# A change to a kernel

A Trainium2 kernel in raw Bass. Each change is traced through the code before it is run; then its result is given, and at the end why.

## The inputs

From the reference program:

~~~python
kernel_name = 'mk_prb_d4_jaxref_r8_6595e9'
~~~

The reference program's inputs, by name, type and shape:

~~~text
L0_attn_z: float32 [8, 256, 128]
L0_attn_wq: float32 [128, 64]
L0_attn_wk: float32 [128, 64]
L0_attn_wv: float32 [128, 64]
L0_attn_fcq_w: float32 [64, 1024]
L0_attn_fcq_b: float32 [1024]
L0_attn_fck_w: float32 [64, 1024]
L0_attn_fck_b: float32 [1024]
L0_attn_fcv_w: float32 [64, 1024]
L0_attn_fcv_b: float32 [1024]
L0_attn_fco_w: float32 [1024, 128]
L0_attn_fco_b: float32 [128]
L0_ffn_ln_g: float32 [128]
L0_ffn_ln_b: float32 [128]
L0_ffn_w_qkv_l: float32 [128, 1536]
L0_ffn_w_out_l: float32 [512, 128]
L0_ffn_null_q: float32 [128]
L0_ffn_rt_q: float32 [1, 128]
L0_ffn_rt_kv: float32 [1, 128]
L0_ffn_rms_g: float32 [128]
L0_ffn_w_q_h: float32 [128, 512]
L0_ffn_w_kv_h: float32 [128, 8, 128]
L0_ffn_null_kv: float32 [2, 8, 64]
L0_ffn_w_out_h: float32 [512, 128]
L1_attn_Wq: float32 [256, 128]
L1_attn_Wk: float32 [256, 128]
L1_attn_Wv: float32 [1024, 128]
L1_attn_Wk_enc: float32 [256, 128]
L1_attn_Wv_enc: float32 [1024, 128]
L1_attn_Wout: float32 [128, 1024]
L1_ffn_w_router: float32 [8, 128]
L1_ffn_w1: float32 [8, 128, 176]
L1_ffn_w2: float32 [8, 176, 128]
L1_ffn_w3: float32 [8, 128, 176]
L2_attn_w_qkv: float32 [384, 128]
L2_attn_w_proj: float32 [128, 128]
L2_attn_b_proj: float32 [128]
L2_ffn_Wr: float32 [128, 8]
L2_ffn_W1: float32 [8, 128, 512]
L2_ffn_W2: float32 [8, 512, 128]
L3_attn_W_in: float32 [512, 128]
L3_attn_conv_w: float32 [256, 1, 4]
L3_attn_conv_b: float32 [256]
L3_attn_W_x: float32 [33, 256]
L3_attn_A_log: float32 [256, 16]
L3_attn_D_param: float32 [256]
L3_attn_W_dt: float32 [256, 1]
L3_attn_b_dt: float32 [256]
L3_attn_W_out: float32 [128, 256]
L3_ffn_qweights: int32 [6, 128, 128]
L3_ffn_scales: float32 [6, 128, 8]
L3_ffn_biases: float32 [6, 128]
L3_ffn_lora_a: float32 [6, 32, 128]
L3_ffn_lora_b: float32 [6, 128, 32]
L3_ffn_ln_gamma: float32 [3, 128]
L3_ffn_ln_beta: float32 [3, 128]
~~~

## The kernel

This version passes the check below. Parts that the changes do not touch are left out, as marked.

~~~python
from contextlib import ExitStack, contextmanager
import numpy as np
import concourse.bass as bass
from concourse import mybir
F32 = mybir.dt.float32
I32 = mybir.dt.int32
BF16 = mybir.dt.bfloat16
ALU = mybir.AluOpType
ACT = mybir.ActivationFunctionType
AXX = mybir.AxisListType.X
BATCH, SEQ, DIM = 8, 256, 128
P = 128
TOKENS = BATCH * SEQ
TILES = TOKENS // P
SUB = SEQ // P
CHUNK = 512
CHUNKS = TOKENS // CHUNK
# ... lines 18 to 35 left out
L3_DC = L3_IN // P
L3_R, L3_GROUP, L3_LIN = 32, 16, 6
PARTS, PART_ROWS = 3, 32
SPREAD_K = PARTS * PART_ROWS
# ... lines 40 to 50 left out
class Steps:
    def __init__(self, engine, sem):
        self.engine, self.sem, self.n = engine, sem, 0
    def add(self, instruction):
        instruction.then_inc(self.sem, 1)
        self.n += 1
        return self.n
    def wait(self):
        self.engine.wait_ge(self.sem, self.n)
def bank(k, i):
    return k.psum[i]
def layer_norm_stage(nc, k, loads=(), first=None):
    with signals(nc, "x_loaded", "weights_loaded", "dve_step", "moments_ready", "rstd_ready", "tile_normed", "group_turned", "group_saved") as s:
        with nc.Block() as block:
# ... lines 65 to 74 left out
            def _(dve):
                step = Steps(dve, s.dve_step)
# ... lines 77 to 88 left out
                for t in range(TILES):
                    nc.vector.tensor_scalar(k.xn[:, t, :], k.x[:, t, :], k.moments[:, t, 0:1], k.rstd[:, t:t + 1],
                                            ALU.subtract, ALU.mult).then_inc(s.tile_normed, 1)
            @block.tensor
            def _(pe):
                if first is not None:
                    pe.wait_ge(s.x_loaded, 32)
                for g in range(CHUNKS):
# ... lines 97 to 103 left out
            def _(act):
                act.wait_ge(s.moments_ready, 1)
                nc.scalar.activation(k.rstd[:, :], k.rstd[:, :], ACT.Sqrt).then_inc(s.rstd_ready, 1)
                for g in range(CHUNKS):
                    act.wait_ge(s.group_turned, g + 1)
                    nc.scalar.activation(k.xnT[:, CHUNK * g:CHUNK * (g + 1)], bank(k, g % 2)[:, :], ACT.Copy).then_inc(s.group_saved, 1)
def layer0_prepare_stage(nc, k, w):
    with signals(nc, "dve_step", "moments_ready", "factors_ready", "light_normed", "rms_normed", "turned", "saved", "logits_made", "logits_saved", "route_dve", "route_act",
                 "fused_made", "fused_saved", "nullw_made", "act_step", "pool_step") as s:
        with nc.Block() as block:
            @block.vector
            def _(dve):
                step = Steps(dve, s.dve_step)
# ... lines 117 to 132 left out
                for t in range(TILES):
                    if t >= 8:
                        dve.wait_ge(s.turned, (t - 8) // CT + 1)
                    nc.vector.tensor_scalar(k.norm8[:, t % 8, :], k.xn[:, t, :], k.moments[:, t, 0:1], k.rstd[:, t:t + 1],
                                            ALU.subtract, ALU.mult).then_inc(s.light_normed, 1)
# ... lines 138 to 155 left out
            def _(act):
# ... lines 157 to 159 left out
                for g in range(2 * CHUNKS):
                    light = g < CHUNKS
                    act.wait_ge(s.turned, g + 1)
                    dst = (w.xlT if light else w.xrT)[:, CHUNK * (g % CHUNKS):CHUNK * (g % CHUNKS + 1)]
                    if light:
                        ins = nc.scalar.activation(dst, bank(k, g % 2)[:, :], ACT.Identity, scale=w.cols[:, 0:1], bias=w.cols[:, 1:2])
                    else:
                        ins = nc.scalar.activation(dst, bank(k, g % 2)[:, :], ACT.Copy, scale=w.cols[:, 2:3])
                    ins.then_inc(s.saved, 1)
                for i in range(6):
                    act.wait_ge(s.fused_made, i + 1)
                    nc.scalar.activation(w.fused[:, i // 2, CHUNK * (i % 2):CHUNK * (i % 2 + 1)], bank(k, 2 + i % 2)[:, :], ACT.Copy)\
                        .then_inc(s.fused_saved, 1)
                act.wait_ge(s.nullw_made, 1)
                act.wait_ge(s.pool_step, 2)
                nc.scalar.activation(w.null_out[0:8, :], bank(k, 4)[0:8, 0:P], ACT.Copy).then_inc(s.act_step, 1)
                nc.scalar.activation(w.qbias[:, :], w.qbias[:, :], ACT.Copy, scale=HD ** -0.5).then_inc(s.act_step, 1)
# ... lines 177 to 183 left out
            def _(pool):
                nc.gpsimd.memset(w.null_out[:, :], 0.0).then_inc(s.pool_step, 1)
                nc.gpsimd.memset(k.null_probsT[:, :], 0.0).then_inc(s.pool_step, 1)
                nc.gpsimd.memset(k.keys[:, :, :], 0.0).then_inc(s.pool_step, 1)
            @block.tensor
            def _(pe):
                for g in range(2 * CHUNKS):
                    light = g < CHUNKS
                    if light:
                        pe.wait_ge(s.light_normed, CT * (g + 1))
                    else:
                        pe.wait_ge(s.rms_normed, CT * (g - CHUNKS + 1))
# ... lines 196 to 212 left out
def descend_dve_first(nc, k):
    return nc.vector.tensor_scalar(k.route_arg[:, :], k.logits[:, :], k.neg_a[:, :], k.floor_m[:, :], ALU.min, ALU.subtract)
def descend_dve_a(nc, k):
    return nc.vector.tensor_scalar(k.neg_a[:, :], k.route_log[:, :], k.floor_m[:, :], k.logk[:, :], ALU.add, ALU.subtract)
# ... lines 217 to 222 left out
    before, at = [], [[] for _ in range(SEQS * HEADS + 6)]
# ... lines 224 to 245 left out
def softmax_attention_stage(nc, k, b, c):
# ... lines 247 to 252 left out
    before, at = attention_jobs(c.kind)
# ... lines 254 to 275 left out
    with signals(nc, "x_copied", "job_made", "query_saved", "act_saved_job", "dve_saved_job", "head_keys", "scores_ready",
                 "masked_ready", "negmax_ready", "probs_ready", "recip_ready", "probs_normed", "turned", "dve_turned", "act_turned",
                 "values_weighed", "out_saved", "null_scores", "null_taken", "null_args", "null_exps", "null_weights", "weights_picked",
                 "route_dve", "route_act", "act_step", "dve_step") as s:
# ... lines 280 to 283 left out
        with nc.Block() as block:
# ... lines 285 to 407 left out
            def _(act):
                def do(job):
# ... lines 410 to 414 left out
                    elif saver(job) == "act":
                        wait_made(act, job)
                        if what == "values":
                            act.wait_ge(s.weights_picked, 1)
                            ins = nc.scalar.activation(k.values[:, q % 2, i // 2, CHUNK:2 * CHUNK], jb[:, :], ACT.Copy, scale=k.route_b[:, 2, SUB * q + i // 2:SUB * q + i // 2 + 1])
                        elif what == "null_probs":
                            ins = nc.scalar.activation(k.null_probsT[0:8, :], jb[0:8, 0:SEQ], ACT.Copy)
                        elif ffn:
                            ins = nc.scalar.activation(k.yT[:, :, :].rearrange("p g n -> p (g n)"), jb[:, :], ACT.Copy)
# ... lines 424 to 438 left out
                def save_out(o):
                    act.wait_ge(s.values_weighed, per_out * (o + 1))
                    nc.scalar.activation(k.outT[:, o // outs % 2, o % outs, :], k.psum[OB[o % 2]][:, 0:SEQ], ACT.Copy).then_inc(s.out_saved, 1)
                def save_turned(g):
# ... lines 443 to 445 left out
                    nc.scalar.activation(k.probsT[:, g % 3, :, :].rearrange("p a n -> p (a n)"), k.psum[TB[g % 2]][:, :], ACT.Copy)\
# ... lines 447 to 467 left out
            def _(dve):
                step = Steps(dve, s.dve_step)
# ... lines 470 to 488 left out
                def do(job):
# ... lines 490 to 494 left out
                    if what == "pair":
                        dve.wait_ge(s.query_saved, PAIRS * q + i + 1)
                        for j in range(2):
                            rows = slice(HD * j, HD * (j + 1))
# ... lines 499 to 598 left out
def route_stage(nc, k, w):
    with signals(nc, "dve_step", "scored", "exped", "weighted", "sent", "spread", "turned", "cols_saved") as s:
        with nc.Block() as block:
            @block.vector
            def _(dve):
                step = Steps(dve, s.dve_step)
                step.add(nc.vector.tensor_scalar(k.logits[:, :], k.logits[:, :], k.neg_a[:, :], 0.0, ALU.subtract, ALU.min))
# ... lines 606 to 616 left out
                for b in range(BATCH):
                    for t in range(SUB):
                        mine = k.route_cols[:, 0, t, b:b + 1]
                        i = SUB * b + t
                        if n >= 2:
                            dve.wait_ge(s.dve_step, step.n - 2)
# ... lines 623 to 659 left out
def taylor_attention_stage(nc, k, b, w):
# ... lines 661 to 664 left out
    with signals(nc, "x_copied", "proj_made", "query_saved", "keys_saved", "values_made", "act_values", "dve_values", "enc_made",
                 "head_query", "scores_ready", "squared", "kernel_ready", "weighed", "dve_step", "out_saved", "y_made", "y_saved",
                 "y_turned", "x_added") as s:
        with nc.Block() as block:
# ... lines 669 to 676 left out
            def _(pe):
# ... lines 678 to 708 left out
                def weigh(h):
# ... lines 710 to 713 left out
                    rows = slice(HD * (h % 2), HD * (h % 2 + 1))
                    ob = k.psum[OB[o % 2]]
                    A, E = w.kernel[:, h % ABUF, :], w.kernel_enc[:, h % ABUF, :]
# ... lines 717 to 736 left out
            def _(act):
                act.wait_ge(s.proj_made, 1)
                nc.scalar.activation(k.queryT[:, 0:2, :].rearrange("p c n -> p (c n)"), k.psum[6][:, :], ACT.Copy).then_inc(s.query_saved, 1)
                for i in range(2):
                    act.wait_ge(s.values_made, i + 1)
                    nc.scalar.activation(k.values[:, 0, 0, CHUNK * i:CHUNK * (i + 1)], k.psum[i][:, :], ACT.Copy).then_inc(s.act_values, 1)
                for i in range(2):
                    act.wait_ge(s.enc_made, i + 1)
                    nc.scalar.activation(w.v_enc[0:L1_ENC, CHUNK * i:CHUNK * (i + 1)], k.psum[(3, 6)[i]][0:L1_ENC, :], ACT.Copy)\
# ... lines 746 to 755 left out
                nc.scalar.activation(k.yT[:, 0, :], k.psum[6][:, 0:SEQ], ACT.Copy).then_inc(s.y_saved, 1)
            @block.vector
            def _(dve):
                step = Steps(dve, s.dve_step)
# ... lines 760 to 773 left out
                for h in range(HEADS + LAG + 1):
                    if h < HEADS:
                        dve.wait_ge(s.squared, 2 * (h + 1))
                        A, E = w.kernel[:, h % ABUF, :], w.kernel_enc[0:L1_ENC, h % ABUF, :]
# ... lines 778 to 785 left out
def gate_stage(nc, k, w_router, renormalise, zeros=(), picks=None):
    E = 8
    with signals(nc, "logits_made", "centred", "exped", "dve_step", "gated", "turned", "saved", "picks_made", "pool_step") as s:
        with nc.Block() as block:
            @block.gpsimd
            def _(pool):
                nc.gpsimd.memset(k.gate_split[:, :, :, :], 0.0).then_inc(s.pool_step, 1)
# ... lines 793 to 797 left out
            def _(pe):
# ... lines 799 to 802 left out
                for g in range(CHUNKS):
                    for j in range(CT):
                        last = nc.tensor.transpose(k.psum[1 + g][0:SPREAD_K, P * j:P * (j + 1)],
# ... lines 806 to 808 left out
            def _(act):
                act.wait_ge(s.centred, 1)
                nc.scalar.activation(k.gate[:, :, :], k.gate[:, :, :], ACT.Exp).then_inc(s.exped, 1)
                for g in range(CHUNKS):
                    act.wait_ge(s.turned, g + 1)
                    nc.scalar.activation(k.row_parts[:, CHUNK * g:CHUNK * (g + 1)], k.psum[1 + g][0:SPREAD_K, :], ACT.Copy).then_inc(s.saved, 1)
            @block.vector
            def _(dve):
                step = Steps(dve, s.dve_step)
# ... lines 818 to 823 left out
                nc.vector.tensor_tensor(k.gate[:, :, :], logits, per_tile, ALU.subtract).then_inc(s.centred, 1)
# ... lines 825 to 853 left out
                dve.wait_ge(s.pool_step, 1)
                for i in range(PARTS):
                    part = k.gate_split[:, :, i, 0:E]
                    step.add(nc.vector.tensor_copy(k.gate_rounded[:, :, :], k.gate[:, :, :]))
                    step.wait()
                    last = nc.vector.tensor_copy(part, k.gate_rounded[:, :, :])
                    if i < PARTS - 1:
                        step.add(nc.vector.tensor_tensor(k.gate[:, :, :], k.gate[:, :, :], k.gate_rounded[:, :, :], ALU.subtract))
# ... lines 862 to 866 left out
        last = nc.tensor.transpose(k.psum[7][:, P * j:P * (j + 1)], k.y_chunk[:, P * j:P * (j + 1)], k.ident[:, :])
# ... lines 868 to 872 left out
def swiglu_experts_stage(nc, k, c, w):
    HB = 3
    with signals(nc, "up_ready", "silu_ready", "product_ready", "hidden_ready", "down_done", "y_made", "y_saved", "y_turned", "x_added") as s:
        with nc.Block() as block:
            @block.tensor
            def _(pe):
                xs, gs = k.xnT[:, bass.ds(c * CHUNK, CHUNK)], k.row_parts[:, bass.ds(c * CHUNK, CHUNK)]
                for i in range(L1_HC + 1):
                    if i < L1_HC:
                        if i >= 2:
                            pe.wait_ge(s.hidden_ready, i - 1)
                        cols = slice(P * i, P * (i + 1))
                        nc.tensor.matmul(k.psum[i % 2][:, :], w.w1[:, cols], xs, start=True, stop=True)
                        nc.tensor.matmul(k.psum[2 + i % 2][:, :], w.w3[:, cols], xs, start=True, stop=True)
                        nc.tensor.matmul(k.psum[4 + i % 2][:, :], w.expert_of[:, cols], gs, start=True, stop=True).then_inc(s.up_ready, 1)
                    if i >= 1:
                        pe.wait_ge(s.hidden_ready, i)
                        last = nc.tensor.matmul(k.psum[6][:, :], w.w2[:, i - 1, :], w.hidden[:, (i - 1) % HB, :], start=(i == 1),
                                                stop=(i == L1_HC))
                        last.then_inc(s.down_done, 1)
                finish_chunk_pe(nc, k, pe, s)
            @block.scalar
            def _(act):
                for i in range(L1_HC):
                    act.wait_ge(s.up_ready, i + 1)
                    if i >= 2:
                        act.wait_ge(s.product_ready, i - 1)
                    nc.scalar.activation(w.silu[:, i % 2, :], k.psum[i % 2][:, :], ACT.Silu).then_inc(s.silu_ready, 1)
                act.wait_ge(s.down_done, L1_HC)
                nc.scalar.activation(k.y_chunk[:, :], k.psum[6][:, :], ACT.Copy).then_inc(s.y_saved, 1)
            @block.vector
            def _(dve):
                for i in range(L1_HC):
                    dve.wait_ge(s.silu_ready, i + 1)
                    if i >= HB:
                        dve.wait_ge(s.down_done, i - HB + 1)
                    hid = w.hidden[:, i % HB, :]
                    nc.vector.tensor_tensor(hid, w.silu[:, i % 2, :], k.psum[2 + i % 2][:, :], ALU.mult).then_inc(s.product_ready, 1)
                    dve.wait_ge(s.product_ready, i + 1)
                    nc.vector.tensor_tensor(hid, hid, k.psum[4 + i % 2][:, :], ALU.mult).then_inc(s.hidden_ready, 1)
                finish_chunk_dve(nc, k, dve, s, c)
def relu_experts_stage(nc, k, c, w):
    HB, UB, STEPS = 3, 4, L2_E * L2_FC
    with signals(nc, "gate_made", "gate_saved", "up_ready", "hidden_ready", "down_done", "y_saved", "y_turned", "x_added") as s:
        with nc.Block() as block:
            @block.tensor
            def _(pe):
                xs, gs = k.xnT[:, bass.ds(c * CHUNK, CHUNK)], k.row_parts[:, bass.ds(c * CHUNK, CHUNK)]
                def spread(e):
                    if e >= 2:
                        pe.wait_ge(s.gate_saved, e - 1)
                    nc.tensor.matmul(k.psum[4 + e % 2][:, :], k.pick_row[0:SPREAD_K, e:e + 1].to_broadcast([SPREAD_K, P]), gs, start=True, stop=True)\
                        .then_inc(s.gate_made, 1)
                spread(0)
                for i in range(STEPS + 2):
                    if i < STEPS:
                        if i % L2_FC == 0 and i // L2_FC + 1 < L2_E:
                            spread(i // L2_FC + 1)
                        if i >= UB:
                            pe.wait_ge(s.hidden_ready, i - UB + 1)
                        nc.tensor.matmul(k.psum[i % UB][:, :], w.w1[:, P * i:P * (i + 1)], xs, start=True, stop=True).then_inc(s.up_ready, 1)
                    if i >= 2:
                        j = i - 2
                        pe.wait_ge(s.hidden_ready, j + 1)
                        nc.tensor.matmul(k.psum[6][:, :], w.w2[:, j, :], w.hidden[:, j % HB, :], start=(j == 0), stop=(j == STEPS - 1))\
                            .then_inc(s.down_done, 1)
                finish_chunk_pe(nc, k, pe, s)
            @block.scalar
            def _(act):
                for e in range(L2_E):
                    act.wait_ge(s.gate_made, e + 1)
                    if e >= 2:
                        act.wait_ge(s.hidden_ready, L2_FC * (e - 1))
                    nc.scalar.activation(w.gate_all[:, e % 2, :], k.psum[4 + e % 2][:, :], ACT.Copy).then_inc(s.gate_saved, 1)
                act.wait_ge(s.down_done, STEPS)
                nc.scalar.activation(k.y_chunk[:, :], k.psum[6][:, :], ACT.Copy).then_inc(s.y_saved, 1)
            @block.vector
            def _(dve):
                for i in range(STEPS):
                    dve.wait_ge(s.up_ready, i + 1)
                    dve.wait_ge(s.gate_saved, i // L2_FC + 1)
                    if i >= HB:
                        dve.wait_ge(s.down_done, i - HB + 1)
                    nc.vector.scalar_tensor_tensor(w.hidden[:, i % HB, :], k.psum[i % UB][:, :], 0.0, w.gate_all[:, i // L2_FC % 2, :],
                                                   ALU.max, ALU.mult).then_inc(s.hidden_ready, 1)
                finish_chunk_dve(nc, k, dve, s, c)
HALF = TOKENS // 2
# ... lines 960 to 988 stand in the diff
                for m in range(2 * L3_DC):
                    for g in range(CHUNKS):
                        if n >= 4:
                            pe.wait_ge(s.in_saved, n - 3)
                        nc.tensor.matmul(k.psum[n % 4][:, :], w.w_in[:, P * m:P * (m + 1)], k.xnT[:, CHUNK * g:CHUNK * (g + 1)],
                                         start=True, stop=True).then_inc(s.in_made, 1)
                        n += 1
                for l in range(L3_LIN):
                    last = nc.tensor.matmul(k.psum[4 + l // 4][:, P * (l % 4):P * (l % 4 + 1)], w.lora_b[:, l, :], w.lora_a[:, l, :],
                                            start=True, stop=True)
                last.then_inc(s.lora_made, 1)
                pe.wait_ge(s.linear_made, 2)
                for l in range(L3_LIN):
                    last = nc.tensor.transpose(k.psum[6 + l // 4][:, P * (l % 4):P * (l % 4 + 1)], w.linear[:, l, :], k.ident[:, :])
                last.then_inc(s.linear_turned, 1)
                pe.wait_ge(s.ssm_ready, L3_DC)
                pe.wait_ge(s.linear_saved, 2)
                for g in range(CHUNKS):
                    for m in range(L3_DC):
                        last = nc.tensor.matmul(k.psum[g][0:SPREAD_K + 1, :], w.w_x[:, m, :], w.xs[:, m, CHUNK * g:CHUNK * (g + 1)],
                                                start=(m == 0), stop=(m == L3_DC - 1))
                    last.then_inc(s.proj_made, 1)
                pe.wait_ge(s.proj_saved, CHUNKS)
                for m in range(L3_DC):
                    for g in range(CHUNKS):
                        last = nc.tensor.matmul(k.psum[4 * m + g][:, :], w.w_dt[:, m, :], w.projT[:, CHUNK * g:CHUNK * (g + 1)], start=True, stop=True)
                    last.then_inc(s.dt_made, 1)
            @block.scalar
            def _(act):
                n = 0
                for m in range(2 * L3_DC):
                    for g in range(CHUNKS):
                        act.wait_ge(s.in_made, n + 1)
                        seqs = slice(2 * g, 2 * g + 2)
                        if m < L3_DC:
                            last = nc.scalar.activation(w.padded[:, m, seqs, L3_CONV - 1:], k.psum[n % 4][:, :].rearrange("p (b n) -> p b n", b=2), ACT.Copy)
                        else:
                            last = nc.scalar.activation(w.z[:, m - L3_DC, CHUNK * g:CHUNK * (g + 1)], k.psum[n % 4][:, :], ACT.Silu)
                        last.then_inc(s.in_saved, 1)
                        n += 1
                for m in range(L3_DC):
                    act.wait_ge(s.conv_made, m + 1)
                    nc.scalar.activation(w.xs[:, m, :], w.xs[:, m, :], ACT.Silu, bias=w.conv_b[:, m:m + 1]).then_inc(s.ssm_ready, 1)
                act.wait_ge(s.linear_turned, 1)
                for i in range(2):
                    width = (4, 2)[i]
                    nc.scalar.activation(w.linearT[:, 4 * i:4 * i + width, :].rearrange("p l n -> p (l n)"), k.psum[6 + i][:, 0:P * width], ACT.Copy)\
                        .then_inc(s.linear_saved, 1)
                act.wait_ge(s.cleared, 2)
                for g in range(CHUNKS):
# ... lines 1039 to 1044 stand in the diff
                    act.wait_ge(s.dt_folded, m + 1)
                    nc.scalar.activation(w.xdt[:, m, :], w.xdt[:, m, :], ACT.Exp).then_inc(s.dt_exped, 1)
                for m in range(L3_DC):
                    act.wait_ge(s.dt_exped, m + 1)
                    nc.scalar.activation(w.xdt[:, m, :], w.xdt[:, m, :], ACT.Ln, bias=1.0).then_inc(s.dt_logged, 1)
            @block.vector
            def _(dve):
                step, conv = Steps(dve, s.dve_step), Steps(dve, s.conv_step)
                step.add(nc.vector.tensor_scalar(w.linear[:, :, :], w.codes[:, :, :], 1.0 / 7.5, -1.0, ALU.mult, ALU.add))
                step.wait()
                grouped = w.linear[:, :, :].rearrange("p l (g n) -> p (l g) n", n=L3_GROUP)
                step.add(nc.vector.tensor_tensor(grouped, grouped, w.scales[:, :].unsqueeze(2).to_broadcast([P, L3_LIN * P // L3_GROUP, L3_GROUP]),
                                                 ALU.mult))
                step.wait()
                dve.wait_ge(s.lora_made, 1)
                for i in range(2):
                    width = (4, 2)[i]
                    part = w.linear[:, 4 * i:4 * i + width, :].rearrange("p l n -> p (l n)")
                    nc.vector.tensor_tensor(part, part, k.psum[4 + i][:, 0:P * width], ALU.add).then_inc(s.linear_made, 1)
                dve.wait_ge(s.cleared, 3)
                for m in range(L3_DC):
                    dve.wait_ge(s.in_saved, CHUNKS * (m + 1))
                    out = w.xs[:, m, :].rearrange("p (b n) -> p b n", b=BATCH)
                    conv.add(nc.vector.tensor_scalar(out, w.padded[:, m, :, 0:SEQ], w.conv_w[:, m, 0:1], None, ALU.mult))
                    for j in range(1, L3_CONV):
                        conv.wait()
                        last = nc.vector.scalar_tensor_tensor(out, w.padded[:, m, :, j:j + SEQ], w.conv_w[:, m, j:j + 1], out, ALU.mult, ALU.add)
                        if j < L3_CONV - 1:
# ... lines 1073 to 1084 stand in the diff
                    dve.wait_ge(s.dt_logged, m + 1)
                    step.add(nc.vector.scalar_tensor_tensor(w.dt[:, m, :], w.dt[:, m, :], 0.0, w.xdt[:, m, :], ALU.max, ALU.add))
                    step.wait()
                    step.add(nc.vector.tensor_tensor(w.xdt[:, m, :], w.dt[:, m, :], w.xs[:, m, :], ALU.mult))
def ssm_scan_stage(nc, k, hf, w):
    UNITS = L3_N * L3_DC
    BUF = 3
    with signals(nc, "b_spread", "c_spread", "c_saved", "decay_ready", "input_ready", "scanned", "weighted", "summed", "dve_step", "y_ready",
                 "out_made", "y_saved", "y_turned", "x_added") as s:
        with nc.Block() as block:
            @block.tensor
            def _(pe):
                def spread(n):
                    if n >= 1:
                        pe.wait_ge(s.input_ready, L3_DC * n)
                    for j in range(2):
                        last = nc.tensor.matmul(k.psum[j][:, :], k.pick_row[0:SPREAD_K, n:n + 1].to_broadcast([SPREAD_K, P]),
                                                k.row_parts[:, bass.ds(hf * HALF + CHUNK * j, CHUNK)], start=True, stop=True)
                    last.then_inc(s.b_spread, 1)
                    if n >= 1:
                        pe.wait_ge(s.c_saved, n)
                    for j in range(2):
                        last = nc.tensor.matmul(k.psum[2 + j][:, :], k.pick_row[0:SPREAD_K, L3_N + n:L3_N + n + 1].to_broadcast([SPREAD_K, P]),
                                                k.row_parts[:, bass.ds(hf * HALF + CHUNK * j, CHUNK)], start=True, stop=True)
                    last.then_inc(s.c_spread, 1)
                def accumulate(u):
                    pe.wait_ge(s.weighted, u + 1)
                    n, m = u // L3_DC, u % L3_DC
                    for j in range(2):
                        last = nc.tensor.matmul(k.psum[4 + 2 * m + j][:, :], k.ident[:, :], w.weighted[:, u % BUF, CHUNK * j:CHUNK * (j + 1)],
                                                start=(n == 0), stop=(n == L3_N - 1))
                    last.then_inc(s.summed, 1)
                spread(0)
                for n in range(L3_N):
                    if n + 1 < L3_N:
                        spread(n + 1)
                    if n >= 1:
                        for m in range(L3_DC):
                            accumulate(L3_DC * (n - 1) + m)
                for m in range(L3_DC):
                    accumulate(L3_DC * (L3_N - 1) + m)
                pe.wait_ge(s.y_ready, L3_DC)
                for j in range(2):
                    for m in range(L3_DC):
                        last = nc.tensor.matmul(k.psum[j][:, :], w.w_out[:, m, :], w.gated[:, m, CHUNK * j:CHUNK * (j + 1)],
                                                start=(m == 0), stop=(m == L3_DC - 1))
                last.then_inc(s.out_made, 1)
                for j in range(2):
                    pe.wait_ge(s.y_saved, j + 1)
                    for t in range(CT):
                        last = nc.tensor.transpose(k.psum[2 + j][:, P * t:P * (t + 1)], w.out_T[:, j, P * t:P * (t + 1)], k.ident[:, :])
                    last.then_inc(s.y_turned, 1)
            @block.scalar
            def _(act):
                for n in range(L3_N):
                    for m in range(L3_DC):
                        u = L3_DC * n + m
                        if u >= BUF:
                            act.wait_ge(s.scanned, u - BUF + 1)
                        nc.scalar.activation(w.decay[:, u % BUF, :, 1:], w.dt[:, m, bass.ds(hf * HALF, HALF)].rearrange("p (b n) -> p b n", n=SEQ)[:, :, 1:],
                                             ACT.Exp, scale=w.a_neg[:, m, n:n + 1]).then_inc(s.decay_ready, 1)
                    act.wait_ge(s.c_spread, n + 1)
                    if n >= 2:
                        act.wait_ge(s.weighted, L3_DC * (n - 1))
                    nc.scalar.activation(w.c_all[:, n % 2, :], k.psum_all[:, 2 * CHUNK:4 * CHUNK], ACT.Copy).then_inc(s.c_saved, 1)
                act.wait_ge(s.out_made, 1)
                for j in range(2):
                    nc.scalar.activation(w.out_T[:, j, :], k.psum[j][:, :], ACT.Copy).then_inc(s.y_saved, 1)
            @block.gpsimd
            def _(pool):
                for u in range(UNITS):
                    pool.wait_ge(s.scanned, u + 1)
                    pool.wait_ge(s.c_saved, u // L3_DC + 1)
                    if u >= BUF:
                        pool.wait_ge(s.summed, u - BUF + 1)
                    nc.gpsimd.tensor_tensor(w.weighted[:, u % BUF, :], w.state[:, u % BUF, :], w.c_all[:, u // L3_DC % 2, :], ALU.mult)\
                        .then_inc(s.weighted, 1)
            @block.vector
            def _(dve):
                step = Steps(dve, s.dve_step)
                for u in range(UNITS):
# ... lines 1166 to 1168 left out
                    nc.vector.tensor_tensor(w.inflow[:, u % 2, :], w.xdt[:, m, bass.ds(hf * HALF, HALF)], k.psum_all[:, 0:HALF], ALU.mult)\
# ... lines 1170 to 1177 left out
                for m in range(L3_DC):
                    step.add(nc.vector.scalar_tensor_tensor(w.gated[:, m, :], w.xs[:, m, bass.ds(hf * HALF, HALF)], w.d_skip[:, m:m + 1],
                                                            k.psum_all[:, CHUNK * (4 + 2 * m):CHUNK * (6 + 2 * m)], ALU.mult, ALU.add))
# ... lines 1181 to 1186 left out
def quantised_ffn_stage(nc, k, w):
    BLOCKS = L3_LIN // 2
    with signals(nc, "first_made", "first_biased", "dve_step", "moments_ready", "rstd_ready", "normed", "turned", "gelu_ready", "second_made",
                 "h_ready", "h_turned", "x_added") as s:
        with nc.Block() as block:
            @block.tensor
            def _(pe):
                n_turn = 0
                for blk in range(BLOCKS):
                    h = k.xnT if blk == 0 else w.hT
                    for g in range(CHUNKS):
                        if blk:
                            pe.wait_ge(s.h_ready, CHUNKS * (blk - 1) + g + 1)
                            pe.wait_ge(s.first_biased, CHUNKS * (blk - 1) + g + 1)
# ... lines 1201 to 1204 left out
                    for g in range(CHUNKS):
# ... lines 1206 to 1217 left out
                for g in range(CHUNKS):
                    pe.wait_ge(s.h_ready, CHUNKS * (BLOCKS - 1) + g + 1)
# ... lines 1220 to 1224 left out
            def _(act):
                n = 0
                for blk in range(BLOCKS):
                    act.wait_ge(s.moments_ready, blk + 1)
                    nc.scalar.activation(k.rstd[:, :], k.rstd[:, :], ACT.Sqrt).then_inc(s.rstd_ready, 1)
                    for g in range(CHUNKS):
# ... lines 1231 to 1237 left out
            def _(dve):
                step = Steps(dve, s.dve_step)
                for blk in range(BLOCKS):
                    for g in range(CHUNKS):
                        dve.wait_ge(s.first_made, CHUNKS * blk + g + 1)
                        if blk:
                            dve.wait_ge(s.turned, CHUNKS * blk)
# ... lines 1245 to 1247 left out
                    dve.wait_ge(s.first_biased, CHUNKS * (blk + 1))
# ... lines 1249 to 1258 left out
                    for t in range(TILES):
                        nc.vector.tensor_scalar(w.y[:, t, :], w.y[:, t, :], k.moments[:, t, 0:1], k.rstd[:, t:t + 1], ALU.subtract, ALU.mult)\
                            .then_inc(s.normed, 1)
                    for g in range(CHUNKS):
                        n = CHUNKS * blk + g
                        dve.wait_ge(s.second_made, n + 1)
                        if blk:
                            dve.wait_ge(s.h_ready, CHUNKS * (blk - 1) + g + 1)
# ... lines 1267 to 1269 left out
                for g in range(CHUNKS):
# ... lines 1271 to 1273 left out
def layer3(nc, k, d):
    with ExitStack() as held:
        def sb(name, shape, dt=F32):
            return held.enter_context(nc.sbuf_tensor(name, shape, dt))
        w = Names(
            w_in=sb("w_in", [P, 4 * P]), conv_w=sb("conv_w", [P, L3_DC, L3_CONV]), conv_b=sb("conv_b", [P, L3_DC]),
            w_x=sb("w_x", [P, L3_DC, SPREAD_K + 1]), a_neg=sb("a_neg", [P, L3_DC, L3_N]), d_skip=sb("d_skip", [P, L3_DC]),
            w_dt=sb("w_dt", [P, L3_DC, P]), b_dt=sb("b_dt", [P, L3_DC]), w_out=sb("w_out3", [P, L3_DC, P]),
# ... lines 1282 to 1284 left out
            xs=sb("xs", [P, L3_DC, TOKENS]), z=sb("z", [P, L3_DC, TOKENS]), dt=sb("dt", [P, L3_DC, TOKENS]), xdt=sb("xdt", [P, L3_DC, TOKENS]),
            projT=sb("projT", [P, TOKENS]), decay=sb("decay", [P, 3, HALF_SEQS, SEQ]))
        loads = [(w.w_in[:, :], d["w_in3"]), (w.conv_w[:, :, :], d["conv_w"]), (w.conv_b[:, :], d["conv_b"]), (w.w_x[:, :, :], d["w_x"]),
                 (w.a_neg[:, :, :], d["a_log"]), (w.d_skip[:, :], d["d_skip"]), (w.w_dt[:, :, :], d["w_dt"]), (w.b_dt[:, :], d["b_dt"]),
# ... lines 1289 to 1292 left out
        with nc.sbuf_tensor("padded", [P, L3_DC, BATCH, L3_CONV - 1 + SEQ], F32) as padded:
            w.padded = padded
            ssm_prepare_stage(nc, k, w)
        with ExitStack() as scan:
            def sc(name, shape):
                return scan.enter_context(nc.sbuf_tensor(name, shape, F32))
# ... lines 1299 to 1303 left out
        with ExitStack() as ffn:
            w.y = k.xn
            w.hT = ffn.enter_context(nc.sbuf_tensor("hT", [P, TOKENS], F32))
            w.gelu = ffn.enter_context(nc.sbuf_tensor("gelu", [P, 2, CHUNK], F32))
            quantised_ffn_stage(nc, k, w)
def layer0(nc, k, d):
    with ExitStack() as held:
        def sb(name, shape):
            return held.enter_context(nc.sbuf_tensor(name, shape, F32))
        w = Names(
# ... lines 1314 to 1317 left out
            route_tokens=sb("route_tokens", [P, BATCH, 16]), xlT=sb("xlT", [P, TOKENS]), xrT=sb("xrT", [P, TOKENS]),
# ... lines 1319 to 1344 left out
def layer1(nc, k, d):
    with ExitStack() as held:
        def sb(name, shape):
            return held.enter_context(nc.sbuf_tensor(name, shape, F32))
        w = Names(
# ... lines 1350 to 1352 left out
            expert_of=held.enter_context(nc.sbuf_tensor("expert_of", [SPREAD_K, L1_E * L1_H], BF16)), causal=sb("causal", [P, SEQ + P]), ones=sb("ones", [P, HD]),
# ... lines 1354 to 1356 left out
        expert_of = k.probs[:, :, :, :].rearrange("p i t n -> p (i t n)")[0:SPREAD_K, 0:L1_E * L1_H]
# ... lines 1358 to 1365 left out
        with nc.Fori(0, CHUNKS) as c:
            swiglu_experts_stage(nc, k, c, w)
def layer2(nc, k, d):
    with ExitStack() as held:
        def sb(name, shape):
            return held.enter_context(nc.sbuf_tensor(name, shape, F32))
# ... lines 1372 to 1375 left out
        pick_row = k.probs[:, 0, 0, 0:PART_ROWS]
# ... lines 1377 to 1385 left out
        with nc.Fori(0, CHUNKS) as c:
# ... lines 1387 to 1394 left out
def build(nc, d, out, layers=4):
    with ExitStack() as held:
        def sb(name, shape, dt=F32):
            return held.enter_context(nc.sbuf_tensor(name, shape, dt))
        k = Names(
            dram=d, scratch=nc.dram_tensor("scratch", (BATCH, SEQ), F32, kind="Internal").ap(),
            psum_all=held.enter_context(nc.psum_tensor("psum_all", [P, 8 * CHUNK], F32)),
            x=sb("x", [P, TILES, P]), xn=sb("xn", [P, TILES, P]), xnT=sb("xnT", [P, TOKENS]), ident=sb("ident", [P, P]),
# ... lines 1403 to 1409 left out
            row_parts=sb("row_parts", [SPREAD_K, TOKENS], BF16), pick_row=sb("pick_row", [P, PART_ROWS], BF16),
            gate_rounded=sb("gate_rounded", [P, TILES, 8], BF16), gate=sb("gate", [P, TILES, 8]), gate_sum=sb("gate_sum", [P, TILES]),
            gate_rank=sb("gate_rank", [P, TILES, 8]), gate_cmp=sb("gate_cmp", [P, 8, TILES, 8]), y_chunk=sb("y_chunk", [P, CHUNK]))
        k.psum = [k.psum_all[:, CHUNK * i:CHUNK * (i + 1)] for i in range(8)]
        with ExitStack() as attn:
            def sa(name, shape):
                return attn.enter_context(nc.sbuf_tensor(name, shape, F32))
            k.xb = sa("xb", [P, 2, 2, SEQ])
            k.keys = sa("keys", [P, HEADS, SEQ])
            k.gate_split = k.keys[:, 0:TILES * SPREAD_K // SEQ, :].rearrange("p h n -> p (h n)")\
# ... lines 1420 to 1450 left out
def lay_out(i):
# ... lines 1452 to 1471 left out
    for h in range(PAIRS):
        rows = slice(HD * (h % 2), HD * (h % 2 + 1))
# ... lines 1474 to 1503 left out
    a["expert_of"] = (np.arange(L1_E * L1_H)[None, :] // L1_H == r[:SPREAD_K, None] % PART_ROWS).astype(f)
    a["pick_row"] = (np.arange(PART_ROWS)[None, :] == r[:, None] % PART_ROWS).astype(f)
# ... lines 1506 to 1525 left out
    w_dt = z((P, L3_DC, P), f)
    w_dt[SPREAD_K] = i["L3_attn_W_dt"].reshape(L3_DC, P)
    a["w_dt"] = w_dt
    for n, m in (("conv_b", "conv_b"), ("d_skip", "D_param"), ("b_dt", "b_dt")):
# ... lines 1530 to 1550 left out
~~~

## The check

Each version is built for the chip and then run in the instruction-level simulator with its race detector on. The run must end, and the outputs must be finite and agree with the reference within bounds. A version can fail by a data race, a semaphore race, a deadlock, NaN or inf, wrong values, a read of memory that it has not written, or a refusal by the build. The simulator fills memory that was never written with NaN and refuses most reads of bytes that still belong to an earlier tile.

## Change 1, to the kernel above

~~~diff
--- before.py
+++ after.py
@@ -960,29 +960,16 @@
 HALF_SEQS = HALF // SEQ
 def ssm_prepare_stage(nc, k, w):
     with signals(nc, "cleared", "in_made", "in_saved", "x_saved", "conv_made", "ssm_ready", "proj_made", "proj_saved", "dt_made", "dt_biased",
-                 "dt_folded", "dt_exped", "dt_logged", "decay_exped", "dve_step", "pool_step", "conv_step", "lora_made", "linear_made", "linear_turned",
+                 "dt_folded", "dt_exped", "dt_logged", "decay_exped", "dve_step", "parts_cut", "rest_left", "conv_step", "lora_made", "linear_made", "linear_turned",
                  "linear_saved") as s:
+        rest = w.padded[:, :, :, :].rearrange("p m b n -> p (m b n)")[0:SPREAD_K, 0:TOKENS]
+        second, third = slice(PART_ROWS, 2 * PART_ROWS), slice(2 * PART_ROWS, SPREAD_K)
         with nc.Block() as block:
             @block.gpsimd
             def _(pool):
                 nc.gpsimd.memset(w.padded[:, :, :, 0:L3_CONV - 1], 0.0).then_inc(s.cleared, 1)
                 nc.gpsimd.memset(w.projT[:, :], 0.0).then_inc(s.cleared, 1)
                 nc.gpsimd.memset(w.decay[:, :, :, 0:1], 0.0).then_inc(s.cleared, 1)
-                step = Steps(pool, s.pool_step)
-                pool.wait_ge(s.proj_saved, CHUNKS)
-                pool.wait_ge(s.conv_made, L3_DC)
-                rest = w.padded[:, :, :, :].rearrange("p m b n -> p (m b n)")[0:SPREAD_K, 0:TOKENS]
-                step.add(nc.gpsimd.tensor_copy(k.row_parts[:, :], w.projT[0:SPREAD_K, :]))
-                step.wait()
-                step.add(nc.gpsimd.tensor_tensor(rest, w.projT[0:SPREAD_K, :], k.row_parts[:, :], ALU.subtract))
-                step.wait()
-                second, third = slice(PART_ROWS, 2 * PART_ROWS), slice(2 * PART_ROWS, SPREAD_K)
-                nc.gpsimd.tensor_copy(k.row_parts[second, :], rest[second, :])
-                step.add(nc.gpsimd.tensor_copy(k.row_parts[third, :], rest[third, :]))
-                step.wait()
-                step.add(nc.gpsimd.tensor_tensor(rest[third, :], rest[third, :], k.row_parts[third, :], ALU.subtract))
-                step.wait()
-                nc.gpsimd.tensor_copy(k.row_parts[third, :], rest[third, :])
             @block.tensor
             def _(pe):
                 n = 0
@@ -1039,6 +1026,10 @@
                     act.wait_ge(s.proj_made, g + 1)
                     nc.scalar.activation(w.projT[0:SPREAD_K + 1, CHUNK * g:CHUNK * (g + 1)], k.psum[g][0:SPREAD_K + 1, :], ACT.Copy)\
                         .then_inc(s.proj_saved, 1)
+                    nc.scalar.activation(k.row_parts[:, CHUNK * g:CHUNK * (g + 1)], k.psum[g][0:SPREAD_K, :], ACT.Copy).then_inc(s.parts_cut, 1)
+                act.wait_ge(s.rest_left, 1)
+                for part in (second, third):
+                    nc.scalar.activation(k.row_parts[part, :], rest[part, :], ACT.Copy).then_inc(s.parts_cut, 1)
                 nc.scalar.preload_act_table_set("natural_log_exp_and_others")
                 nc.scalar.activation(w.a_neg[:, :, :], w.a_neg[:, :, :], ACT.Exp).then_inc(s.decay_exped, 1)
                 for m in range(L3_DC):
@@ -1073,12 +1064,16 @@
                             conv.add(last)
                         else:
                             last.then_inc(s.conv_made, 1)
+                dve.wait_ge(s.parts_cut, CHUNKS)
+                nc.vector.tensor_tensor(rest, w.projT[0:SPREAD_K, :], k.row_parts[:, :], ALU.subtract).then_inc(s.rest_left, 1)
                 for m in range(L3_DC):
                     dve.wait_ge(s.dt_made, m + 1)
                     nc.vector.tensor_scalar(w.dt[:, m, :], k.psum_all[:, 4 * CHUNK * m:4 * CHUNK * (m + 1)], w.b_dt[:, m:m + 1], None, ALU.add)\
                         .then_inc(s.dt_biased, 1)
                     dve.wait_ge(s.dt_biased, m + 1)
                     nc.vector.scalar_tensor_tensor(w.xdt[:, m, :], w.dt[:, m, :], -1.0, w.dt[:, m, :], ALU.mult, ALU.min).then_inc(s.dt_folded, 1)
+                dve.wait_ge(s.parts_cut, CHUNKS + 2)
+                nc.vector.tensor_tensor(k.row_parts[third, :], rest[third, :], k.row_parts[third, :], ALU.subtract)
                 dve.wait_ge(s.decay_exped, 1)
                 step.add(nc.vector.tensor_scalar(w.a_neg[:, :, :], w.a_neg[:, :, :], -1.0, None, ALU.mult))
                 for m in range(L3_DC):
~~~

### Trace

1. Hunks in order.
 - Signals: `pool_step` goes; `parts_cut` and `rest_left` arrive. `rest` (a view of `w.padded`, partitions 0 to 95, 2048 columns) and the slices `second` (32 to 63) and `third` (64 to 95) move to the head of the stage.
 - GpSimd: the whole residue chain after the three memsets goes, with its waits on `proj_saved` 4, `conv_made` 2 and its own `pool_step`.
 - ScalarE: each of the four chunks gets a second activation, `k.psum[g][0:SPREAD_K, :]` into `k.row_parts`, incrementing `parts_cut`. After the chunks come a wait on `rest_left` 1 and two copies from `rest` into `row_parts` at `second` and `third`, each incrementing `parts_cut`.
 - VectorE after the convolution: wait `parts_cut` 4, then `rest = projT - row_parts` with an increment of `rest_left`. After the dt loop: wait `parts_cut` 6, then an in-place subtraction on `row_parts[third]`.

2. Constants. TOKENS = 2048, CHUNK = 512, CHUNKS = 4, PARTS*PART_ROWS = 96. `w_in` is 4*P wide and is indexed by m in `range(2 * L3_DC)`, so L3_DC = 2. `padded` holds 2*8*259 = 4144 columns per partition, so `rest` with 2048 fits. `w.padded = padded` is set before `ssm_prepare_stage(nc, k, w)` is called, so the earlier definition finds its name. No tensor is added, so space does not change.

3. Can any wait fail to be met? PE gives `proj_made` 1 to 4 without needing the new semaphores. ScalarE raises `parts_cut` to 4. VectorE has finished its convolution by then, passes, and raises `rest_left` to 1. ScalarE passes and raises `parts_cut` to 6. PE needs only `proj_saved` 4 for the dt matmuls, so `dt_made` 1 and 2 arrive, and VectorE gives `dt_folded` 1 and 2. Its wait on `parts_cut` 6 needs only the two copies, which stand before the Exp work. `decay_exped` follows. There is no cycle, and each new semaphore is incremented by one engine only.

4. Does the write of `rest` hit live data in `padded`? The readers of `padded` are the convolution instructions on VectorE. `parts_cut` 4 follows `proj_made`, which follows `pe.wait_ge(s.ssm_ready, L3_DC)`; that follows ScalarE's `act.wait_ge(s.conv_made, m + 1)` for m = 0 and 1. The last convolution has therefore completed, and the removed `conv_made` wait is replaced by this chain. The GpSimd memset of `padded` is covered by `dve.wait_ge(s.cleared, 3)`.

5. Is `projT` complete when VectorE reads it? Its four writes each precede a `parts_cut` activation on ScalarE's queue, which the Trainium skill's PSUM page describes as strict FIFO. The page does not by itself spell out completion order between two ScalarE instructions. Every projT write except the g = 3 one is followed by further ScalarE work, and the g = 3 write is directly followed by the instruction whose completion is awaited. This is at most a small doubt, and does not decide anything here.

6. Bank use around the new PSUM read. For chunk g, ScalarE now runs two reads of bank g:
 - `projT[...] <- k.psum[g][0:SPREAD_K + 1, :]` with `.then_inc(s.proj_saved, 1)`;
 - `row_parts[...] <- k.psum[g][0:SPREAD_K, :]` with `.then_inc(s.parts_cut, 1)`.
 First trip: g = 0, `proj_saved` 1, `parts_cut` 1. Middle trip: g = 2, values 3 and 3. Last trip: g = 3, `proj_saved` becomes 4 when the first read of bank 3 ends, and the second read of bank 3 has yet to run.

7. Who reuses banks 0 to 3, and after what? PE has `pe.wait_ge(s.proj_saved, CHUNKS)` and then, for m = 0, `nc.tensor.matmul(k.psum[4 * m + g][:, :], ..., start=True, stop=True)` for g = 0, 1, 2, 3. These are banks 0 to 3, all 128 partitions. The wait is met at `proj_saved` = 4, so it does not cover the `row_parts` activation of g = 3. Is some other wait between them? The printed PE lines from that wait to `last.then_inc(s.dt_made, 1)` hold none; `parts_cut` is awaited only by VectorE. Nothing makes ScalarE's second read of bank 3 wait for PE either, nor could that be wanted. So PE's write of bank 3 and ScalarE's read of bank 3 (partitions 0 to 95, columns 0 to 511) are unordered.

8. Does timing close it? PE has three matmuls into banks 0, 1 and 2 before bank 3, while the ScalarE copy takes roughly 186 + 0.833*512 = 613 ns. The read may often finish first, but a duration is not an order. The same skill page asks for semaphores per bank and quadrant, and here the same bytes are involved. For banks 0 to 2 the second reads precede the g = 3 projT activation on ScalarE's queue, so those are better protected; bank 3 is bare.

9. `row_parts` accesses. ScalarE's rewrite of `second` and `third` waits on `rest_left` 1, which is incremented by the VectorE instruction that reads all of `row_parts`. Step 4's ordering also gives ScalarE finished `rest` bytes. VectorE's in-place subtraction waits for `parts_cut` 6, so both copies have landed. Nothing in the printed part of this stage touches `row_parts` later.

10. Values. Part 0 is the bf16 of the projection, part 1 the bf16 of the residue, and part 2 is residue minus its bf16, rounded on output to bf16. This is the old chain with the last rounding folded into the subtraction, so the result agrees.

11. Operands. ScalarE reads PSUM and SBUF and writes bf16 only to SBUF. VectorE's two SBUF inputs start both at partition 0 or both at 64, the same quadrant. GpSimd touches no PSUM. These are legal.

12. Weighing. Builder rules, deadlock, values and overlay memory show no fault. One access is unordered on every schedule: the g = 3 read of `k.psum[3]` into `row_parts` against the m = 0, g = 3 dt matmul, gated only by `proj_saved` 4. With the race detector on, the expected outcome is a report of a data race on PSUM bank 3.

Verdict before the run: it fails with a data race (chance of passing: 5 in 100).

### Result

The version failed with a data race.

~~~text
PsumBankConflict: PSUM bank conflict (core 0): PE WRITE(psum_all) and the earlier Activation READ(psum_all) both use PSUM bank 3, partitions 0-31, and nothing orders them: the earlier instruction is Activation instruction #1827 and engine PE is only synchronized with Activation instructions through #1826.
Prior Instruction I-6686 : ACT Activation out=[dt.bfloat16@row_parts_set+1536:[[2048, 96], [1, 512]]] in=[dt.float32@psum_all_set+1536:[[4096, 96], [1, 512]], 0, 1, 0] func=ActivationFunctionType.Copy  update:S[parts_cut]++1
Current Instruction I-6628 :  PE Matmult out=[dt.float32@psum_all_set+1536:[[4096, 128], [1, 512]]] in=[dt.float32@projT_set+1536:[[2048, 128], [1, 512]], dt.float32@w_dt_set:[[256, 128], [1, 128]]] start_tensor_calc=True stop_tensor_calc=True tile_size=(128, 128) tile_position=(0, 0)  update:S[dt_made]++1
~~~

## Trying a fix

Step 7 found it: Activation #1827 is the g = 3 `row_parts` read of bank 3, incrementing `parts_cut`; the PE Matmult is m = 0, g = 3 of the dt loop. `proj_saved` 4 covers only #1826. PE also needs a wait for `parts_cut` 4.

~~~diff
--- before.py
+++ after.py
@@ -997,4 +997,5 @@
                     last.then_inc(s.proj_made, 1)
                 pe.wait_ge(s.proj_saved, CHUNKS)
+                pe.wait_ge(s.parts_cut, CHUNKS)
                 for m in range(L3_DC):
                     for g in range(CHUNKS):
~~~

`parts_cut` 4 comes from the g = 3 read itself, so all second reads of banks 0 to 3 precede the dt matmuls. Increments 5 and 6 follow the four counted ones through `rest_left`, so they do not race with this wait. ScalarE reaches 4 without any dt result, so no cycle appears. What remains is a second fault in the moved residue chain, hidden until now; tracing its waits and operands shows none. Chance of passing: 90 in 100.

The patched version passed the check.

The pass confirms that the added wait orders the fourth `row_parts` read before the dt matmuls; the patched version was not run on a chip. It cures the fault and keeps the whole change. It gives up the overlap of that read with the m = 0 matmuls into banks 0 to 2; a wait just before m = 0, g = 3 would do by the code. The cause's "covers only #1826" is false: the message says "through #1826".

## Why change 1 failed

The deciding rule is in the Trainium skill's PSUM page: accesses by two engines to one bank and quadrant need a semaphore between them. Before the change GpSimd cut the parts from `w.projT` in SBUF, so the `proj_saved` activation was the last reader of bank 3. By that page, hardware does not arbitrate: an overlap raises `PSUM_COLLISION` and corrupts reads. Whether timing would produce the overlap was not run.

The trace in hindsight. The forecast before the run was right. Steps 6 and 7 decided it, and both hold.

Step 9 is false in "Step 4's ordering also gives ScalarE finished `rest` bytes". Step 4 orders only the convolution and the GpSimd memset before the write of `rest`; the finished bytes come from `rest_left` 1, incremented by the subtraction that writes them.

The result agrees with step 8's split: coverage through #1826 includes the earlier second reads, so only bank 3 is bare. The patched version keeps the conversions, the in-place subtraction and the `rest` overlay, so these meet the check. No verdict rested on left-out lines.

To carry over. When a second PSUM read is added behind the instruction whose semaphore frees the bank, check the last trip: the other engine's next access must be ordered after the last reader's completion, for example by a wait on its increment or on that of a later compute instruction of its engine. Earlier trips may already be covered, since they stand in the queue before the instruction whose increment is awaited.
